# A change to a kernel

A Trainium2 kernel in raw Bass. Each change is traced through the code before it is run; then its result is given, and at the end why.

## The inputs

From the reference program:

~~~python
kernel_name = 'mk_recurrent_d2_jaxref_r4_34e7bc'
~~~

The reference program's inputs, by name, type and shape:

~~~text
L0_attn_x: float32 [1, 4096, 256]
L0_attn_log_A_real: float32 [256, 64]
L0_attn_A_imag: float32 [256, 64]
L0_attn_C_re: float32 [256, 64]
L0_attn_C_im: float32 [256, 64]
L0_attn_log_dt: float32 [256]
L0_attn_D: float32 [256]
L0_attn_ln_w: float32 [256]
L0_attn_ln_b: float32 [256]
L0_ffn_weight: float32 [256, 256]
L0_ffn_disha: float32 [64, 256]
L1_attn_Wqkv: float32 [256, 768]
L1_attn_Wo: float32 [256, 256]
L1_attn_conv_w: float32 [256, 7]
L1_ffn_Wg: float32 [256, 32]
L1_ffn_W1: float32 [32, 256, 128]
L1_ffn_W2: float32 [32, 128, 256]
L1_ffn_W3: float32 [32, 256, 128]
L1_ffn_Ws1: float32 [256, 256]
L1_ffn_Ws2: float32 [256, 256]
L1_ffn_Ws3: float32 [256, 256]
~~~

## The kernel

This version passes the check below. Parts that the changes do not touch are left out, as marked.

~~~python
from contextlib import ExitStack
import concourse.bass as bass
from concourse import mybir
F32 = mybir.dt.float32
BF16 = mybir.dt.bfloat16
I32 = mybir.dt.int32
U32 = mybir.dt.uint32
ALU = mybir.AluOpType
ACT = mybir.ActivationFunctionType
AX_X = mybir.AxisListType.X
P = 128
T, D = 4096, 256
NC = T // P
NST = 64
GH = 8
# ... lines 16 to 23 left out
NJ = T // P
NH, DH = 8, 32
NE, TOPK = 32, 4
HM, HS = 128, 256
CAP = 4 * T * TOPK // NE
GT = 256
NTL = T * TOPK // P + NE
NGR = NTL // 2
SLOTS = NTL * P
SHIFTS = [64, 32, 16, 8, 4, 2, 1]
OFFSETS = [0] + [1 << i for i in range(12)]
RING = 4
# ... lines 36 to 44 left out
        self.eng, self.sem, self.n = eng, sem, 0
# ... lines 46 to 57 left out
    def sb(self, name, shape, dt=F32):
        return self.stack.enter_context(self.nc.sbuf_tensor(name, shape, dt, side=self.side))
    def ps(self, name, shape, dt=F32):
        return self.stack.enter_context(self.nc.psum_tensor(name, shape, dt))
    def sem(self, name):
        Core.used.append(self.nc.alloc_semaphore(name=name))
        return Core.used[-1]
# ... lines 65 to 81 left out
def clear_slots(sp, xs_dram, zero, cleared, first, last):
    ROWS = 1024
    for i in range(first, last):
        sp.dma_start(xs_dram[i * ROWS:(i + 1) * ROWS, :].rearrange("(p r) d -> p r d", p=P),
# ... lines 86 to 89 left out
def stage_norm_gate0_and_constants(nc, x, weight, disha, log_a_re, a_im, c_re, c_im, log_dt, ident, XN, G0, zero, xs_dram,
                                   g0_dram, turns, EAA, EAB, CM, MB, MI2, W4):
    KD = D // P
# ... lines 93 to 95 left out
    with Core(nc) as k:
# ... lines 97 to 101 left out
        zeroed, cleared, parked = k.sem("a_zeroed"), k.sem("a_cleared"), k.sem("a_parked")
# ... lines 103 to 125 left out
        with nc.Block() as block:
            @block.sync
            def _(sp):
# ... lines 129 to 139 left out
                clear_slots(sp, xs_dram, zero, cleared, 0, CLEARS_FIRST)
                sp.wait_ge(cleared, 16 * CLEARS_FIRST)
            @block.gpsimd
            def _(pool):
                link = Chain(pool, pool_link)
                make_identity(pool, link, ident[:])
# ... lines 146 to 204 left out
            def _(pe):
                pe.wait_ge(ident_ready, 1)
                pe.wait_ge(raw_in, 64)
                for i in range(4):
                    last = pe.transpose(btp[:, i, :], raw[i][:].rearrange("p g n -> p (g n)"), ident[:])
                last.then_inc(btp_ready, 1)
                pe.wait_ge(w_in, 48)
                for j in range(KD):
                    for d in range(KD):
                        last = pe.transpose(wt[:, d, j * P:(j + 1) * P], wraw[:, j, d * P:(d + 1) * P], ident[:])
                last.then_inc(wt_ready, 1)
                def transposes(c):
                    pe.wait_ge(xn_ready, c + 1)
                    for d in range(KD):
                        last = pe.transpose(tp[c % 2][:, d, :], XN[:, c, d * P:(d + 1) * P], ident[:])
# ... lines 220 to 338 left out
def stage_s4d_states(nc, d_skip, turns, EAA, EAB, CM, MB, MI2, ident, XN, Y, S, zero, xs_dram, v_dram, kp_dram):
    with Core(nc) as k:
# ... lines 341 to 349 left out
        V = [k.sb(f"c_v{b}", [P, 2, GH, P]) for b in two]
# ... lines 351 to 380 left out
        with nc.Block() as block:
            @block.gpsimd
            def _(pool):
# ... lines 384 to 392 left out
                pool.tensor_scalar(D2[:], D2[:], ident[:, P - 1:P], None, ALU.add).then_inc(d2_ready, 1)
            @block.vector
            def _(ve):
# ... lines 396 to 413 left out
                def powers(g):
# ... lines 415 to 421 left out
                    ve.tensor_tensor(V[b][:, 0, :, :], ea[:], co[b][:], ALU.mult).then_inc(v_half, 1)
                    ve.tensor_tensor(V[b][:, 1, :, :], ea[:], si[b][:], ALU.mult).then_inc(v_ready, 1)
# ... lines 424 to 499 left out
            def _(pe):
                def turn_powers(g):
                    pe.wait_ge(v_ready, g + 1)
                    for m in range(2 * GH):
# ... lines 504 to 506 left out
                        last = pe.transpose(vtp[:, n % 3, m % 4, :], V[g % 2][:, m // GH, m % GH, :], ident[:])
                        if m % 4 == 3:
                            last.then_inc(vtp_ready, 1)
                def taps(g):
# ... lines 511 to 514 left out
                    for h in range(GH):
                        k0 = 32 * (h % 4)
                        for r in range(2):
                            pe.matmul(ktp[k0:k0 + 2, h // 4, :], CM[:, g * GH + h, r, :], V[g % 2][:, r, h, :],
                                      start=(r == 0), stop=False)
                        last = pe.matmul(ktp[k0:k0 + 2, h // 4, :], D2[:, :, g * GH + h], ident[:], start=False, stop=True)
# ... lines 521 to 531 left out
                def turn_inputs(g):
# ... lines 533 to 535 left out
                    for a in range(2):
                        for r in range(2):
                            last = pe.transpose(bp[g % 2][:, r, 4 * a:4 * a + 4, :].rearrange("p h c -> p (h c)"),
                                                bts[g % 2][:, a, r, :], ident[:])
# ... lines 540 to 560 left out
            def _(sp):
# ... lines 562 to 577 left out
                for g in range(NG):
                    sp.wait_ge(v_ready, g + 1)
                    sp.dma_start(v_dram[g], V[g % 2][:].rearrange("p r h l -> p (r h l)")).then_inc(v_stored[g % 2], 16)
# ... lines 581 to 584 left out
                    clear_slots(sp, xs_dram, zero, cleared, min(CLEARS_FIRST + g, CLEARS_SECOND), min(CLEARS_FIRST + g + 1, CLEARS_SECOND))
# ... lines 586 to 590 left out
def toeplitz(kp_dram, g, i):
    return bass.AP(kp_dram.tensor, (i * P + g * GH) * 2 * P, [[1, P], [2 * P, GH], [1, P]])
def stage_scan_and_outputs(nc, x, ln_w, ln_b, W4, S, XN, Yt, G0, X, ident, g0_dram, v_dram, kp_dram):
    DEPTH = 4
    XPARTS = 4
    NE_ = NG - NN
    with Core(nc) as k:
# ... lines 598 to 611 left out
        rows_in, x_in, g_in = k.sem("e_rows_in"), *([k.sem(f"e_{n}_in{i}") for i in range(XPARTS)] for n in "xg")
# ... lines 613 to 617 left out
        with nc.Block() as block:
            @block.sync
            def _(sp):
                for n in range(NE_ + NG):
                    if n >= DEPTH:
                        old = n - DEPTH
                        if old < NE_:
                            sp.wait_ge(yt_ready, old + 1)
                        else:
                            sp.wait_ge(yv_ready, old - NE_ + 1)
# ... lines 628 to 634 left out
            def _(act):
                for dst, src in ((lw, ln_w), (lb, ln_b)):
                    act.dma_start(dst[:], src.partition_broadcast(P)).then_inc(rows_in, 16)
# ... lines 638 to 655 left out
            def _(pe):
# ... lines 657 to 680 left out
                def turn(g):
# ... lines 682 to 684 left out
                    for m in range(4):
                        last = pe.transpose(tr[g % 2][:, m // 2, 4 * (m % 2):4 * (m % 2) + 4, :].rearrange("p h c -> p (h c)"),
                                            zs[g % 2][:, m, :], ident[:])
# ... lines 688 to 698 left out
            def _(ve):
# ... lines 700 to 716 left out
                ve.wait_ge(rows_in, 32)
# ... lines 718 to 728 left out
def stage_mix0(nc, X, w_qkv, w_gate, ws1, ws2, ws3, ident, XN, G0, Y, XT, WQKV, WS, LG, zero, xs_dram, x1_dram,
               xn1_dram):
    DVE_SHARE = 2
    with Core(nc) as k:
# ... lines 733 to 738 left out
        x1_ready, xn1_ready, stored = k.sem("f_x1_ready"), k.sem("f_xn1_ready"), k.sem("f_stored")
# ... lines 740 to 748 left out
        def block_of(a, i):
            return a[:, bass.ds(i * BC, BC), :]
        def dram_block(a, i):
            return a[bass.ds(i * BC * P, BC * P), :].rearrange("(c s) d -> s c d", s=P)
# ... lines 753 to 759 left out
        with nc.Block() as block:
            @block.sync
            def _(sp):
# ... lines 763 to 767 left out
                clear_slots(sp, xs_dram, zero, cleared, CLEARS_SECOND, CLEARS)
                with sp.Fori(0, NBK) as i:
                    sp.wait_ge(xn1_ready, i + 1)
                    sp.wait_ge(xn1_scaled, i + 1)
                    sp.dma_start(dram_block(xn1_dram, i), block_of(XN, i)).then_inc(xn1_stored, 16)
# ... lines 773 to 775 left out
            def _(act):
# ... lines 777 to 780 left out
                with act.Fori(0, NBK) as i:
                    for j in range(BC):
                        c = i * BC + j
                        ins = act.activation(Y[:, c, :], Y[:, c, :], ACT.Identity, bias=shift[:, bass.ds(c, 1)],
                                             scale=rstd[:, bass.ds(c, 1)])
                    ins.then_inc(norm_ready, 1)
                with act.Fori(0, NBK) as i:
                    act.wait_ge(x1_ready, i + 1)
                    act.dma_start(dram_block(x1_dram, i), block_of(Y, i)).then_inc(stored, 16)
# ... lines 790 to 801 left out
                act.wait_ge(stored, 16 * NBK)
            @block.tensor
            def _(pe):
# ... lines 805 to 816 left out
                for i in range(NBK):
                    for half in range(2):
# ... lines 819 to 824 left out
                        for d in range(D // P):
                            for u in range(2):
                                last = pe.transpose(tp[half][:, d, u * P:(u + 1) * P],
                                                    XN[:, BC * i + 2 * half + u, d * P:(d + 1) * P], ident[:])
# ... lines 829 to 833 left out
                for j in range(NJ // LQ):
                    last = pe.transpose(LG[j // LQ][:, j % LQ * P:(j % LQ + 1) * P], LT[:, j, :], ident[:])
# ... lines 836 to 879 left out
def token_rows(a, j):
    return a.rearrange("(p j) d -> p j d", j=NJ)[:, bass.ds(j, 1), :].rearrange("p a d -> p (a d)")
# ... lines 882 to 893 left out
def stage_projections_and_routing(nc, ident, XT, WQKV, LG, WS, conv_w, xn1_dram, z_dram, conv_dram, xs_dram, Q, K, V, KVB,
                                  WK, SIDX, GIDX, EXP, SH, MASK):
    KD = D // P
# ... lines 897 to 902 left out
    with Core(nc) as k:
# ... lines 904 to 912 left out
        OH, G1 = K[:, 0:TOPK, :, :], K[:, 0:5, :, :].rearrange("p h j e -> p (h j) e")
        A, B, FRESH = (K[:, n, :, :].rearrange("p j e -> p (j e)") for n in (4, 5, 6))
        SL, E = K[:, 6, :, :], K[:, 6, :, :]
        M8, IF, W4 = K[:, 7, :, 0:8], K[:, 7, :, 8:16], K[:, 7, :, 16:16 + TOPK]
        I8 = K[:, 7, :, 24:32].bitcast(U32)
        total, POS, KEPT = k.sb("h_total", [P, NJ]), K[:, 7, :, 20:20 + TOPK], K[:, 7, :, 8:8 + TOPK]
# ... lines 919 to 946 left out
        def by_head(a):
            return a.rearrange("p (h d) -> p h d", h=NH)
        with nc.Block() as block:
            @block.sync
            def _(sp):
                sp.dma_start(cw[:], conv_w.rearrange("(m c) t -> c m t", c=P)).then_inc(cw_in, 16)
                for j in range(RING):
                    sp.dma_start(xr[j][:], token_rows(xn1_dram, j)).then_inc(row_in[j], 16)
                for j in range(RING, SENT_EARLY):
                    sp.wait_ge(sent[j % RING], 16 * TOPK * (j // RING))
                    sp.dma_start(xr[j % RING][:], token_rows(xn1_dram, j)).then_inc(row_in[j % RING], 16)
            @block.gpsimd
            def _(pool):
# ... lines 960 to 972 left out
                pool.memset(KVB[:], 0.0).then_inc(blank, 1)
                link(pool.memset(SH[:], 0.0))
                link(pool.affine_select(out=SH[:], in_=SH[:], compare_op=ALU.not_equal, fill=1.0, base=-SHIFTS[0],
                                        pattern=[[1, P + SHIFTS[0]]], channel_multiplier=-1))
                link(pool.memset(MASK[:], 0.0))
                for s, o in enumerate(OFFSETS):
                    link(pool.affine_select(out=MASK[:, s, :], in_=MASK[:, s, :], compare_op=ALU.is_ge, fill=-FAR,
                                            base=-o, pattern=[[1, NJ]], channel_multiplier=NJ))
                pool.wait_ge(routed, 1)
                for j in range(SENT_EARLY):
                    pool.wait_ge(row_in[j % RING], 16 * (j // RING) + 16)
                    for n in range(TOPK):
                        pool.indirect_dma_start(xs_dram, bass.IndirectOffsetOnAxis(SIDX[:, j, n:n + 1], 0),
                                                xr[j % RING][:], None, bounds_check=SLOTS - 1, oob_is_err=False
                                                ).then_inc(sent[j % RING], 16)
                for b in range(RING):
                    pool.wait_ge(sent[b], 16 * TOPK * len(range(b, SENT_EARLY, RING)))
            @block.tensor
            def _(pe):
                def turn_values(j):
# ... lines 993 to 995 left out
                    for m in range(KD):
                        last = pe.transpose(vtp[j % 2][:, m, :], vs[j % 2][:, m * P:(m + 1) * P], ident[:])
# ... lines 998 to 1021 left out
                def sums(j):
# ... lines 1023 to 1025 left out
                    for m in range(KD):
                        last = pe.matmul(kv[m][:, 0:P], fk[b][:, m * P:(m + 1) * P], V[:, 4 * m:4 * m + 4, j, :],
# ... lines 1028 to 1076 left out
            def _(act):
# ... lines 1078 to 1081 left out
                for j in range(NJ):
                    b = j % 2
                    act.wait_ge(qv_ready, j + 1)
                    act.copy(Q[:, :, j, :], by_head(qvp[b][:, 0:D])).then_inc(q_taken, 1)
# ... lines 1086 to 1088 left out
                    act.copy(V[:, :, j, :], by_head(qvp[b][:, D:2 * D])).then_inc(v_taken, 1)
# ... lines 1090 to 1104 left out
                def send_z(j):
                    act.wait_ge(zs_ready, j + 1)
                    act.dma_start(token_rows(z_dram, j), zs[j % 2][:]).then_inc(z_stored[j % 2], 16)
                def send_conv(n):
                    m, i = n // NCB, n % NCB
                    act.wait_ge(conv_ready, n + 1)
                    act.dma_start(conv_dram[:, m, CB * i:CB * i + CB, :], ca[n % 2][:]).then_inc(conv_stored[n % 2], 16)
# ... lines 1112 to 1118 left out
                for u in range(NJ // 2):
                    for j in (2 * u, 2 * u + 1):
                        act.wait_ge(k_ready, j + 1)
                        act.copy(K[:, :, j, :], by_head(kgp[j % 2])).then_inc(k_taken, 1)
# ... lines 1123 to 1142 left out
            def _(ve):
# ... lines 1144 to 1148 left out
                def over_choices(a):
                    return a.unsqueeze(1).to_broadcast([P, TOPK, NJ, NE])
# ... lines 1151 to 1167 left out
                tt(OH, over_choices(ie[:].unsqueeze(1).to_broadcast([P, NJ, NE])),
                   IF[:, :, 0:TOPK].rearrange("p j n -> p n j").unsqueeze(3).to_broadcast([P, TOPK, NJ, NE]), ALU.is_equal)
                a3 = by_expert(A).rearrange("p e j -> p j e")
                tt(a3, OH[:, 0, :, :], OH[:, 1, :, :], ALU.add)
                for n in range(2, TOPK):
# ... lines 1173 to 1193 left out
                link(ve.tensor_copy(SIDX[:], POS[:]))
# ... lines 1195 to 1201 left out
                tt(W4, M8[:, :, 0:TOPK], top.to_broadcast([P, NJ, TOPK]), ALU.subtract)
# ... lines 1203 to 1206 left out
                link(ve.tensor_copy(GIDX[:], POS[:]))
# ... lines 1208 to 1211 left out
                link(ve.tensor_copy(EXP[:], ex[:]))
# ... lines 1213 to 1215 left out
                tt(WK[:], W4, KEPT[:], ALU.mult)
                tt(WK[:], WK[:], total[:].unsqueeze(2).to_broadcast([P, NJ, TOPK]), ALU.mult)
# ... lines 1218 to 1233 left out
                        ins = ve.scalar_tensor_tensor(ca[n % 2][:], v, w, ca[n % 2][:], ALU.mult, ALU.add)
                    ins.then_inc(conv_ready if o == KCONV - 1 else tapped, 1)
                def gates(u, m):
                    n, own = KD * u + m, th[u % 2][:, m, :]
                    ve.wait_ge(th_ready, n + 1)
                    ve.scalar_tensor_tensor(own, own, 1.0, hp[m][:, 0, :], ALU.add, ALU.mult).then_inc(half_gate, 1)
                    ve.wait_ge(half_gate, n + 1)
                    ve.tensor_tensor(own, own, hp[m][:, 1, :], ALU.mult).then_inc(gate_ready, 1)
                def add_keys(j):
                    ve.wait_ge(fk_ready, j + 1)
                    if j == 1:
                        link(ve.tensor_tensor(fs[:], fk[0][:], fk[1][:], ALU.add))
                    elif j > 1:
                        link(ve.tensor_tensor(fs[:], fs[:], fk[j % 2][:], ALU.add))
                def smaller(j):
                    ve.wait_ge(k_taken, j + 1)
                    if j >= 2:
                        ve.wait_ge(fk_ready, j - 1)
                    ve.tensor_scalar(by_head(low[j % 2][:]), K[:, :, j, :], 0.0, None, ALU.min).then_inc(low_ready, 1)
                def features(j):
                    b = j % 2
                    ve.wait_ge(ex_ready, j + 1)
                    if j == 0:
                        ve.wait_ge(vt_ready, NJ)
                    if j >= 2:
                        ve.wait_ge(kv_done, j - 1)
                    ve.scalar_tensor_tensor(by_head(fk[b][:]), K[:, :, j, :], 0.0, by_head(low[b][:]), ALU.max, ALU.add
                                            ).then_inc(fk_ready, 1)
                    add_keys(j)
                done = 0
                for u in range(NJ // 2):
                    smaller(2 * u)
                    smaller(2 * u + 1)
                    for j in (2 * u, 2 * u + 1):
                        if u:
                            gates(u - 1, j % 2)
                        upto = len(taps) * (j + 1) // NJ
                        for n, o in taps[done:upto]:
                            tap(n, o)
                        done = upto
                        features(j)
                ve.sem_inc(fs_ready, 1)
                for m in range(KD):
                    gates(NJ // 2 - 1, m)
                ve.wait_ge(kv_done, NJ + 1)
                ve.wait_ge(blank, 1)
                for h in range(NH):
# ... lines 1281 to 1287 stand in the diff
    STEPS = 2 * NO
    NEAR = OFFSETS.index(NJ)
    HALF = NJ // 2
# ... lines 1291 to 1302 stand in the diff
    hidden_step = [max(gate_step[g] - 3, gate_step[g - 2] + 1 if g >= 2 else 0) for g in range(NGR)]
    turn_step, move_step = [], []
    for g in range(NGR):
        turn_step.append(max(gate_step[g] - 6, move_step[g - 1] if g else 0))
        move_step.append(max(turn_step[g], hidden_step[g - 2] if g >= 2 else 0))
    silu_step = [max(gate_step[g] - 2, hidden_step[g]) for g in range(NGR)]
    def due(steps, t):
        return [g for g in range(NGR) if steps[g] == t]
    def half_step(n):
        u = n // 2
        return STEPS * (u // 14) + NO * (u // 7 % 2) + 2 * (u % 7)
    HALVES = 2 * 14 * NH
    with Core(nc) as k:
        PR = [k.sb(f"j_pr{i}", [P, NJ, DH]) for i in range(NPR)]
        prod, acc = k.sb("j_prod", [P, NJ, DH]), k.sb("j_acc", [P, NJ, DH])
# ... lines 1318 to 1325 stand in the diff
        gate = [k.sb(f"j_gate{b}", [P, GT]) for b in range(2)]
        ob = [k.sb(f"j_ob{b}", [P, 2, D]) for b in range(2)]
        tp, op = k.ps("j_tp", [P, KD, GT]), k.ps("j_op", [P, 2, D])
        hp = [k.ps(f"j_hp{b}", [P, 2, GT]) for b in range(2)]
        slot = [k.ps(f"j_slot{i}", [P, HALF, DH]) for i in range(NSLOT)]
        SC = k.ps("j_sc", [P, NO, NJ])
        wa_in, x_in = ([k.sem(f"j_{n}_in{b}") for b in range(2)] for n in ("wa", "x"))
        wb_in = [k.sem(f"j_wb_in{r}") for r in range(RING)]
        tp_ready, xT_ready, h_ready, th_ready = (k.sem(f"j_{n}_ready") for n in ("tp", "xT", "h", "th"))
        gate_ready, o_ready, ob_ready = (k.sem(f"j_{n}") for n in ("gated", "o", "ob"))
        stored = [k.sem(f"j_stored{b}") for b in range(2)]
        ring = range(RING)
        xr = [ob[b // 2][:, b % 2, :] for b in ring]
        row_in = [k.sem(f"j_row_in{b}") for b in ring]
        sent, scattered = [k.sem(f"j_sent{b}") for b in ring], k.sem("j_scattered")
        vl, led = k.sem("j_vl"), k.sem("j_led")
        moved, taken, wrapped = (k.sem(f"j_{n}") for n in ("moved", "taken", "wrapped"))
        shifted, exped, weighed, folded = (k.sem(f"j_{n}") for n in ("shifted", "exped", "weighed", "folded"))
        def columns(hf):
            return slice(HALF * hf, HALF * hf + HALF)
        with nc.Block() as block:
            @block.sync
            def _(sp):
                def load_tokens(g, b, first):
                    if not first:
                        sp.wait_ge(tp_ready, g - 1)
                    sp.dma_start(xs[b][:], xs_dram[bass.ds(g * GT, GT), :].rearrange("(t p) d -> p t d", p=P)
                                 ).then_inc(x_in[b], 16)
                def load_weights(g, r, first):
                    b = r % 2
                    e = [sp.value_load(EXP[0:1, bass.ds(2 * g + t, 1)], min_val=0, max_val=NE - 1) for t in range(2)]
                    if first < 2:
                        sp.wait_ge(h_ready, g - 1)
                    for t in range(2):
                        for i, w in enumerate((w1, w3)):
                            sp.dma_start(WA[b][:, t, i, :, :], w[bass.ds(e[t], 1)].rearrange("e (p k) n -> p (e k) n", k=KD)
                                         ).then_inc(wa_in[b], 16)
                    if first < 1:
                        sp.wait_ge(o_ready, g - RING + 1)
                    for t in range(2):
                        sp.dma_start(WB[r][:, t, :], w2[bass.ds(e[t], 1)].rearrange("e p n -> p (e n)")
                                     ).then_inc(wb_in[r], 16)
                for n, j in enumerate(range(SENT_EARLY, NJ)):
                    if n >= RING:
                        sp.wait_ge(sent[n % RING], 16 * TOPK * (n // RING))
                    sp.dma_start(xr[n % RING], token_rows(xn1_dram, j)).then_inc(row_in[n % RING], 16)
                sp.wait_ge(scattered, 1)
# ... lines 1373 to 1377 left out
                with sp.Fori(1, NGR // RING - 1) as i:
# ... lines 1379 to 1381 left out
                for g in range(NGR - RING, NGR):
                    load_weights(g, g % RING, 0)
                    if g + 2 < NGR:
                        load_tokens(g + 2, g % 2, False)
            @block.tensor
            def _(pe):
                def transposes(g):
# ... lines 1389 to 1392 left out
                    for t in range(2):
                        for d in range(KD):
                            last = pe.transpose(tp[:, d, t * P:(t + 1) * P], xs[b][:, t, d:D:KD], ident[:])
                    last.then_inc(tp_ready, 1)
                def hidden(g):
# ... lines 1398 to 1402 left out
                    for i in range(2):
                        for t in range(2):
                            own = slice(t * P, (t + 1) * P)
                            for d in range(KD):
                                last = pe.matmul(hp[b][:, i, own], WA[b][:, t, i, d, :], xT[b][:, d, own],
                                                 start=(d == 0), stop=(d == KD - 1))
                    last.then_inc(h_ready, 1)
                def outputs(g):
# ... lines 1411 to 1415 left out
                    for t in range(2):
                        last = pe.matmul(op[:, t, :], gate[b][:, t * P:(t + 1) * P], WB[r][:, t, :], start=True, stop=True)
                    last.then_inc(o_ready, 1)
                def move(n):
                    u, hf = n // 2, n % 2
                    h, src, i = u // 14, (K, V)[u // 7 % 2], u % 7
# ... lines 1422 to 1426 left out
                    pe.matmul(slot[n % NSLOT][:], SH[:, SHIFTS[0] - (1 << i):SHIFTS[0] - (1 << i) + P], src[:, h, columns(hf), :],
# ... lines 1428 to 1432 left out
                for t in range(STEPS * NH + TAIL):
# ... lines 1434 to 1443 left out
            def _(act):
# ... lines 1445 to 1447 left out
                def keep_wrap(h, which):
# ... lines 1449 to 1451 left out
                    act.copy(lead[which][:, HALF:HALF + NJ, :], (K, V)[which][:, h, :, :]).then_inc(led, 1)
# ... lines 1453 to 1458 left out
                    act.wait_ge(h_ready, g + 1)
                    if g >= 2:
                        act.wait_ge(gate_ready, g - 1)
                    act.activation(th[g % 2][:], hp[g % 2][:, 0, :], ACT.Silu).then_inc(th_ready, 1)
                def move_out(g):
                    act.wait_ge(o_ready, g + 1)
                    if g >= 2:
                        act.wait_ge(stored[g % 2], 16 * (g // 2))
                    act.copy(ob[g % 2][:], op[:]).then_inc(ob_ready, 1)
                def store(g):
                    act.wait_ge(ob_ready, g + 1)
                    act.dma_start(o_dram[g * GT:(g + 1) * GT, :].rearrange("(t p) d -> p t d", p=P), ob[g % 2][:]
                                  ).then_inc(stored[g % 2], 16)
                act.preload_act_table(ACT.Exp)
                for t in range(STEPS * NH + TAIL):
                    h, s = (t - 1) // STEPS, (t - 1) % STEPS
                    if h < NH and s % NO == 0 and t >= 1:
                        keep_wrap(h, s // NO)
                    if h < NH and s == NO - 1 and t >= 1:
                        exponentials(h)
                    for g in due(gate_step, t - 1):
                        move_out(g)
                    for g in due(silu_step, t):
                        silu(g)
                    for g in due(gate_step, t - 1):
                        store(g)
                    for g in due(move_step, t):
                        move_xT(g)
                for b in range(2):
                    act.wait_ge(stored[b], 8 * NGR)
            @block.gpsimd
            def _(pool):
                for n, j in enumerate(range(SENT_EARLY, NJ)):
                    pool.wait_ge(row_in[n % RING], 16 * (n // RING) + 16)
                    for i in range(TOPK):
                        pool.indirect_dma_start(xs_dram, bass.IndirectOffsetOnAxis(SIDX[:, j, i:i + 1], 0),
                                                xr[n % RING], None, bounds_check=SLOTS - 1, oob_is_err=False
                                                ).then_inc(sent[n % RING], 16)
                for b in ring:
                    pool.wait_ge(sent[b], 16 * TOPK * len(range(SENT_EARLY + b, NJ, RING)))
                pool.sem_inc(scattered, 1)
                for h in range(NH):
                    for i in range(1, NO if h < NH - 1 else NO - BY_DVE):
                        n = NO * h + i
                        pool.wait_ge(weighed, n + 1)
                        if h or i > 1:
                            pool.wait_ge(folded, (NO - 1) * h + i - 1)
# ... lines 1506 to 1511 stand in the diff
                def gates(t):
                    for g in due(gate_step, t):
                        ve.wait_ge(th_ready, g + 1)
                        if g >= 2:
                            ve.wait_ge(o_ready, g - 1)
                        ve.tensor_tensor(gate[g % 2][:], th[g % 2][:], hp[g % 2][:, 1, :], ALU.mult
                                         ).then_inc(gate_ready, 1)
                def every(count):
                    return mx[:].unsqueeze(1).to_broadcast([P, count, NJ])
                def back(a, h, which, o):
                    return a[:, h, :, :] if o == 0 else lead[which][:, HALF - o:HALF - o + NJ, :]
                by_token = SC[:].rearrange("p s j -> p j s")
                for h in range(NH):
                    for pos, o in enumerate(ORDER):
                        s, q = OFFSETS.index(o), Q[:, h, :, :]
                        if o >= NJ:
                            for hf in range(2):
                                n = 28 * h + pos + hf
                                ve.wait_ge(moved, n + 1)
                                ve.tensor_tensor(prod[:, columns(hf), :], q[:, columns(hf), :], slot[n % NSLOT][:],
                                                 ALU.mult).then_inc(taken, 1)
                            ve.wait_ge(taken, 28 * h + pos + 2)
                        else:
                            if o == 1:
                                ve.wait_ge(wrapped, 2 * h + 1)
                                ve.wait_ge(led, 2 * h + 1)
                            link(ve.tensor_tensor(prod[:], q, back(K, h, 0, o), ALU.mult))
                        link(ve.tensor_reduce(SC[:, s, :], prod[:], AX_X, ALU.add))
                        gates(STEPS * h + pos)
                    link(ve.tensor_tensor(SC[:], SC[:], MASK[:], ALU.add))
                    link(ve.tensor_reduce(mx[:], by_token, AX_X, ALU.max))
                    ve.tensor_tensor(SC[:], SC[:], every(NO), ALU.subtract).then_inc(shifted, 1)
                    ve.wait_ge(exped, h + 1)
                    link(ve.tensor_reduce(mx[:], by_token, AX_X, ALU.add))
                    link(ve.reciprocal(mx[:], mx[:]))
                    link(ve.tensor_tensor(SC[:, 0:NEAR, :], SC[:, 0:NEAR, :], every(NEAR), ALU.mult))
                    link(ve.tensor_tensor(far[:], SC[:, NEAR:NO, :], every(NO - NEAR), ALU.mult))
                    for pos, o in enumerate(ORDER):
# ... lines 1550 to 1556 stand in the diff
                        if o >= NJ:
                            for hf in range(2):
                                n = 28 * h + 14 + pos + hf
                                ve.wait_ge(moved, n + 1)
                                ve.tensor_tensor(dst[:, columns(hf), :], slot[n % NSLOT][:], w[:, columns(hf), :],
                                                 ALU.mult).then_inc(taken, 1)
                            ve.wait_ge(taken, 28 * h + 14 + pos + 2)
                        else:
                            if o == 1:
                                ve.wait_ge(wrapped, 2 * h + 2)
                                ve.wait_ge(led, 2 * h + 2)
                            link(ve.tensor_tensor(dst[:], back(V, h, 1, o), w, ALU.mult))
                        ve.sem_inc(weighed, 1)
                        gates(STEPS * h + NO + pos)
                        if h == NH - 1 and pos == NO - BY_DVE + 1:
                            link(ve.tensor_tensor(prod[:], PR[(i - 1) % NPR][:], dst[:], ALU.add))
                        elif h == NH - 1 and pos > NO - BY_DVE + 1:
                            link(ve.tensor_tensor(prod[:], prod[:], dst[:], ALU.add))
# ... lines 1575 to 1581 stand in the diff
        wo = k.sb("m_wo", [P, KD, D])
        two, ring = range(2), range(RING)
        xr = [k.sb(f"m_xn{b}", [P, D]) for b in ring]
# ... lines 1585 to 1591 stand in the diff
        rz = [k.sb(f"m_rz{b}", [P, KD, 4]) for b in two]
        hs = [k.sb(f"m_h{b}", [P, D]) for b in two]
        hT = [k.sb(f"m_hT{b}", [P, KD, P]) for b in two]
        th = [k.sb(f"m_th{b}", [P, D]) for b in two]
        res = [k.sb(f"m_res{b}", [P, D]) for b in two]
        qp = [k.ps(f"m_qp{b}", [P, KD, P]) for b in two]
        lp = [k.ps(f"m_lp{b}", [P, KD, LW]) for b in two]
# ... lines 1599 to 1605 stand in the diff
        hT_ready, ap_ready, f_ready, th_ready = (k.sem(f"m_{n}_ready") for n in ("hT", "ap", "f", "th"))
        res_ready = k.sem("m_res_ready")
        def heads(a, j):
            return a[:, :, j, :]
        def by_head(a):
            return a[:].rearrange("p (h d) -> p h d", h=NH)
        def rows_of(eng, j):
            eng.wait_ge(rows_in[j % RING], 48 * (j // RING) + 48)
        with nc.Block() as block:
            @block.sync
            def _(sp):
                sp.dma_start(wo[:], w_o.rearrange("(k p) n -> p k n", p=P)).then_inc(wo_in, 16)
                def store(j, b):
                    sp.dma_start(token_rows(out[0], j), res[b][:]).then_inc(stored[b], 16)
                def load(j, r, first):
                    if not first:
                        sp.wait_ge(res_ready, j - RING + 1)
                        store(j - RING, r % 2)
                    for dst, src in ((zr, z_dram), (xr, xn1_dram), (x1, x1_dram)):
                        sp.dma_start(dst[r][:], token_rows(src, j)).then_inc(rows_in[r], 16)
                    sp.dma_start(cT[r][:], conv_dram[:, :, bass.ds(j, 1), :].rearrange("c m a p -> c m (a p)")
                                 ).then_inc(cT_in[r], 16)
                by_rings(sp, NJ, load)
                for j in range(NJ - RING, NJ):
                    sp.wait_ge(res_ready, j + 1)
                    store(j, j % 2)
                for b in two:
# ... lines 1633 to 1643 stand in the diff
            @block.tensor
            def _(pe):
                pe.wait_ge(wo_in, 16)
                def turn_features(j):
                    b = j % 2
                    pe.wait_ge(fq_ready, j + 1)
                    for d in range(KD):
                        last = pe.transpose(qp[b][:, d, :], fq[b][:, d * P:(d + 1) * P], ident[:])
                    last.then_inc(qp_ready, 1)
                def convolved_and_rows(j):
                    r, b = j % RING, j % 2
                    pe.wait_ge(cT_in[r], 16 * (j // RING) + 16)
                    if j >= 2:
                        pe.wait_ge(res_ready, j - 1)
                    for d in range(KD):
                        pe.matmul(ap[b][:], cT[r][:, d, :], wo[:, d, :], start=(d == 0), stop=False)
                    rows_of(pe, j)
                    pe.matmul(ap[b][:], ident[:], xr[r][:], start=False, stop=False)
                def linear(j):
                    b = j % 2
                    pe.wait_ge(fqT_ready, j + 1)
                    for m in range(KD):
                        last = pe.matmul(lp[b][:, m, :], fqT[b][:, m, :], KVB[:, m, :], start=True, stop=True)
                    last.then_inc(lp_ready, 1)
                def attended(j):
                    b = j % 2
                    pe.wait_ge(hs_ready, j + 1)
                    for d in range(KD):
                        last = pe.transpose(hp[b][:, d, :], hs[b][:, d * P:(d + 1) * P], ident[:])
                    last.then_inc(hp_ready, 1)
                    pe.wait_ge(hT_ready, j + 1)
                    for d in range(KD):
                        last = pe.matmul(ap[b][:], hT[b][:, d, :], wo[:, d, :], start=False, stop=(d == KD - 1))
                    last.then_inc(ap_ready, 1)
                for j in range(NJ + 1):
                    if j < NJ:
                        turn_features(j)
                    if j >= 1:
                        convolved_and_rows(j - 1)
                    if j < NJ:
                        linear(j)
                    if j >= 1:
                        attended(j - 1)
            @block.scalar
            def _(act):
                act.preload_act_table(ACT.Exp)
                def exp(j):
# ... lines 1691 to 1693 left out
                    act.activation(by_head(ex[b]), heads(Q, j), ACT.Relu, scale=-1.0).then_inc(min_ready, 1)
# ... lines 1695 to 1697 left out
                for j in range(NJ + 1):
# ... lines 1699 to 1703 left out
                    if j >= 1:
# ... lines 1705 to 1707 left out
                        act.wait_ge(f_ready, i + 1)
# ... lines 1709 to 1712 left out
            def _(ve):
# ... lines 1714 to 1720 left out
                def expert(j, n):
                    z = zr[j % RING]
                    return ve.scalar_tensor_tensor(z[:], gt[j % RING][:, n, :], WK[:, j, n:n + 1], z[:],
                                                   ALU.mult, ALU.add)
                def features(j):
                    b = j % 2
                    ve.wait_ge(ex_ready, j + 1)
                    ve.scalar_tensor_tensor(by_head(fq[b]), heads(Q, j), 0.0, by_head(ex[b]), ALU.max, ALU.add
                                            ).then_inc(fq_ready, 1)
                def attention_and_experts(j):
# ... lines 1731 to 1740 left out
                    ve.wait_ge(got[r], 16 * TOPK * (j // RING) + 16 * TOPK)
# ... lines 1742 to 1752 left out
                    ve.tensor_tensor(by_head(h), heads(K, j), by_head(h), ALU.add).then_inc(hs_ready, 1)
                    need(z2)
                    expert(j, TOPK - 1).then_inc(f_ready, 1)
                def gated(j):
# ... lines 1757 to 1762 left out
                    if j >= 2:
                        ve.wait_ge(stored[b], 16 * (j // 2))
# ... lines 1765 to 1773 left out
def gated_s4d_then_ripple_moe(nc, x, log_a_re, a_im, c_re, c_im, log_dt, d_skip, ln_w, ln_b, ffn_w, disha,
                              w_qkv, w_o, conv_w, w_gate, w1, w2, w3, ws1, ws2, ws3, out):
    g0_dram = nc.dram_tensor("gates", (P, NC, D), F32, kind="Internal").ap()
    v_dram = nc.dram_tensor("v_powers", (NG, P, 2 * GH * P), F32, kind="Internal").ap()
    kp_dram = nc.dram_tensor("padded_taps", (D, 2 * P), F32, kind="Internal").ap()
    x1_dram = nc.dram_tensor("x1", (T, D), F32, kind="Internal").ap()
    xn1_dram = nc.dram_tensor("xn1", (T, D), F32, kind="Internal").ap()
    z_dram = nc.dram_tensor("shared_out", (T, D), F32, kind="Internal").ap()
    conv_dram = nc.dram_tensor("convolved", (P, D // P, NJ, P), F32, kind="Internal").ap()
    xs_dram = nc.dram_tensor("slots_in", (SLOTS, D), F32, kind="Internal").ap()
    o_dram = nc.dram_tensor("slots_out", (SLOTS, D), F32, kind="Internal").ap()
    Core.used = []
    with Core(nc) as k:
        ident = k.sb("ident", [P, P])
        with Core(nc) as l0:
            zero = l0.sb("zero", [P, D])
            XN, G0 = l0.sb("XN", [P, NC, D]), l0.sb("G0", [P, NC, D])
            late = Core(nc, "right")
            logits = Core(nc)
            with Core(nc) as s4d:
                held = Core(nc, "right")
                S = held.sb("S", [P, NC, 2, P])
                W4 = held.sb("W4", [P, 2, 2, P])
                with Core(nc) as m:
                    turns = m.sb("turns", [P, P])
                    EAA, EAB = m.sb("EAA", [P, P, LA]), m.sb("EAB", [P, P, LB])
                    CM = m.sb("CM", [P, P, 2, 2])
                    MB, MI2 = m.sb("MB", [P, 2, P]), m.sb("MI2", [P, 2, P])
                    stage_norm_gate0_and_constants(nc, x, ffn_w, disha, log_a_re, a_im, c_re, c_im, log_dt, ident, XN, G0,
                                                   zero, xs_dram, g0_dram, turns, EAA, EAB, CM, MB, MI2, W4)
                    Y = G0[:].rearrange("p c d -> p (c d)").rearrange("p (g m n) -> p g m n", g=NG, m=4)
                    stage_s4d_states(nc, d_skip, turns, EAA, EAB, CM, MB, MI2, ident, XN, Y, S, zero, xs_dram, v_dram,
                                     kp_dram)
                X, G1 = s4d.sb("X", [P, NC, D]), s4d.sb("G1", [P, NC, D])
                stage_scan_and_outputs(nc, x, ln_w, ln_b, W4, S, XN, Y, G1, X, ident, g0_dram, v_dram, kp_dram)
                held.stack.close()
                XT = late.sb("XT", [P, D // P, NJ, P])
                WQKV = late.sb("WQKV", [P, D // P, 3 * D])
                WS = [late.sb(f"WS{n}", [P, D // P, HS]) for n in (1, 3, 2)]
                LG = [logits.ps(f"LG{n}", [P, 2 * D]) for n in range(2)]
                stage_mix0(nc, X, w_qkv, w_gate, ws1, ws2, ws3, ident, X, G1, XN, XT, WQKV, WS, LG, zero, xs_dram, x1_dram, xn1_dram)
        k.recycle()
        with Core(nc) as l1:
            WK = l1.sb("WK", [P, NJ, TOPK])
            SIDX, GIDX = l1.sb("SIDX", [P, NJ, TOPK], U32), l1.sb("GIDX", [P, NJ, TOPK], U32)
            EXP = l1.sb("EXP", [P, NTL], I32)
            SH, MASK = l1.sb("SH", [P, P + SHIFTS[0]]), l1.sb("MASK", [P, len(OFFSETS), NJ])
            KVB = l1.sb("KVB", [P, 2, P + 4])
            Q, K, V = (l1.sb(n, [P, NH, NJ, DH]) for n in "QKV")
            stage_projections_and_routing(nc, ident, XT, WQKV, LG, WS, conv_w, xn1_dram, z_dram, conv_dram, xs_dram, Q, K, V, KVB,
# ... lines 1824 to 1832 stand in the diff
        'L1_ffn_Ws3']
_OUTS = [((1, 4096, 256), 'float32')]
def kernel(**inputs):
    import numpy as _np
    import concourse.bacc as _bacc
    from concourse import mybir as _mybir
    from concourse.bass_utils import run_bass_kernel_spmd as _run
    nc = _bacc.Bacc("TRN2", target_bir_lowering=False, num_devices=1)
    arrays, args = {}, []
    for name in _INS:
        a = _np.ascontiguousarray(inputs[name])
        arrays[f"in_{name}_dram"] = a
        args.append(nc.dram_tensor(f"in_{name}_dram", a.shape, _mybir.dt.from_np(a.dtype), kind="ExternalInput").ap())
    for i, (shape, dtype) in enumerate(_OUTS):
        dt = _mybir.dt.from_np(_np.dtype(dtype))
        args.append(nc.dram_tensor(f"out_{i}_dram", shape, dt, kind="ExternalOutput").ap())
    gated_s4d_then_ripple_moe(nc, *args)
    r = _run(nc, [arrays], core_ids=[0])
    return r.results[0]["out_0_dram"]
~~~

## The check

Each version is built for the chip and then run in the instruction-level simulator with its race detector on. The run must end, and the outputs must be finite and agree with the reference within bounds. A version can fail by a data race, a semaphore race, a deadlock, NaN or inf, wrong values, a read of memory that it has not written, or a refusal by the build. The simulator fills memory that was never written with NaN and refuses most reads of bytes that still belong to an earlier tile.

## Change 1, to the kernel above

~~~diff
--- before.py
+++ after.py
@@ -1281,7 +1281,7 @@
                     m, q = h // 4, slice(DH * (h % 4), DH * (h % 4) + DH)
                     ve.tensor_copy(KVB[q, m, q], kv[m][q, q])
                     ve.tensor_copy(KVB[q, m, P + h % 4:P + h % 4 + 1], kv[m][q, P:P + 1])
-def stage_experts_and_attention(nc, w1, w2, w3, xn1_dram, xs_dram, o_dram, ident, SIDX, SH, MASK, EXP, Q, K, V):
+def stage_experts_and_attention(nc, w1, w2, w3, xn1_dram, xs_dram, o_dram, ident, SIDX, GIDX, SH, MASK, EXP, Q, K, V, GT0, got):
     KD = D // P
     NO = len(OFFSETS)
     ORDER = [32, 0, 64, 1, 128, 2, 256, 4, 512, 8, 1024, 16, 2048]
@@ -1291,12 +1291,12 @@
     NSLOT = 3
     NPR = 6
     TAIL = 6
-    BY_DVE = 4
+    BY_DVE = 7
     SCALE = float(DH) ** -0.5
     def elapsed(t):
         h, s = t // STEPS, t % STEPS
         return 54.0 * h + (2.5 * s if s <= NO else 2.5 * NO + 5.0 + 1.25 * (s - NO))
-    START, END = 44.0, elapsed(STEPS * NH - 1)
+    START, END = 44.0, elapsed(STEPS * NH - 1 - STEPS // 4)
     def gates_after(t):
         return min(NGR, max(0, 1 + int((elapsed(t) - START) * NGR / (END - START)))) if elapsed(t) >= START else 0
     gate_step = [next(t for t in range(STEPS * NH) if gates_after(t) > g or t == STEPS * NH - 1) for g in range(NGR)]
@@ -1318,8 +1318,8 @@
         lead = [k.sb(f"j_lead{i}", [P, HALF + NJ, DH]) for i in range(2)]
         mx = k.sb("j_mx", [P, NJ])
         far = k.sb("j_far", [P, NO - NEAR, NJ])
-        WA = [k.sb(f"j_wa{b}", [P, 2, 2, KD, HM]) for b in range(2)]
-        WB = [k.sb(f"j_wb{r}", [P, 2, D]) for r in range(RING)]
+        WA = [GT0[b][:].rearrange("p n d -> p (n d)").rearrange("p (t i k m) -> p t i k m", t=2, i=2, k=KD) for b in range(2)]
+        WB = [GT0[2 + r // 2][:, 2 * (r % 2):2 * (r % 2) + 2, :] for r in range(RING)]
         xs = [k.sb(f"j_xs{b}", [P, 2, D]) for b in range(2)]
         xT = [k.sb(f"j_xT{b}", [P, KD, GT]) for b in range(2)]
         th = [k.sb(f"j_th{b}", [P, GT]) for b in range(2)]
@@ -1506,6 +1506,13 @@
                         first = PR[(n - 1) % NPR] if i == 1 else acc
                         dst = K[:, h, :, :] if i == NO - 1 else acc[:]
                         pool.tensor_tensor(dst, first[:], PR[n % NPR][:], ALU.add).then_inc(folded, 1)
+                pool.wait_ge(o_ready, NGR)
+                for b in range(2):
+                    pool.wait_ge(stored[b], 8 * NGR)
+                for j in range(RING):
+                    for n in range(TOPK):
+                        pool.indirect_dma_start(GT0[j][:, n, :], None, o_dram,
+                                                bass.IndirectOffsetOnAxis(GIDX[:, j, n:n + 1], 0)).then_inc(got[j], 16)
             @block.vector
             def _(ve):
                 link = Chain(ve, vl)
@@ -1550,7 +1557,8 @@
                         i = NO * h + pos
                         if i >= NPR:
                             old = i - NPR
-                            ve.wait_ge(folded, (NO - 1) * (old // NO) + max(1, old % NO))
+                            by_pool = NO - 1 if old < NO * (NH - 1) else NO - BY_DVE - 1
+                            ve.wait_ge(folded, (NO - 1) * (old // NO) + max(1, min(old % NO, by_pool)))
                         w = far[:, OFFSETS.index(o) - NEAR, :] if o >= NJ else SC[:, OFFSETS.index(o), :]
                         w = w.unsqueeze(2).to_broadcast([P, NJ, DH])
                         dst = PR[i % NPR]
@@ -1575,7 +1583,7 @@
                 ve.wait_ge(folded, (NO - 1) * NH - BY_DVE)
                 for hf in range(2):
                     ve.tensor_tensor(K[:, NH - 1, columns(hf), :], acc[:, columns(hf), :], prod[:, columns(hf), :], ALU.add)
-def stage_mix1(nc, w_o, xn1_dram, x1_dram, z_dram, o_dram, conv_dram, ident, Q, K, KVB, WK, GIDX, out):
+def stage_mix1(nc, w_o, xn1_dram, x1_dram, z_dram, o_dram, conv_dram, ident, Q, K, KVB, WK, GIDX, gt, got, out):
     KD = D // P
     LW = P + 4
     with Core(nc) as k:
@@ -1585,7 +1593,6 @@
         x1 = [k.sb(f"m_x1{b}", [P, D]) for b in ring]
         zr = [k.sb(f"m_z{b}", [P, D]) for b in ring]
         cT = [k.sb(f"m_cT{b}", [P, KD, P]) for b in ring]
-        gt = [k.sb(f"m_gt{b}", [P, TOPK, D]) for b in ring]
         ex = [k.sb(f"m_ex{b}", [P, D]) for b in two]
         fq = [k.sb(f"m_fq{b}", [P, D]) for b in two]
         fqT = [k.sb(f"m_fqT{b}", [P, KD, P]) for b in two]
@@ -1599,7 +1606,7 @@
         hp = [k.ps(f"m_hp{b}", [P, KD, P]) for b in two]
         ap = [k.ps(f"m_ap{b}", [P, D]) for b in two]
         wo_in, cT_in = k.sem("m_wo_in"), [k.sem(f"m_cT_in{b}") for b in ring]
-        rows_in, got = [k.sem(f"m_rows_in{b}") for b in ring], [k.sem(f"m_got{b}") for b in ring]
+        rows_in = [k.sem(f"m_rows_in{b}") for b in ring]
         vl, stored = k.sem("m_vl"), [k.sem(f"m_stored{b}") for b in two]
         min_ready, ex_ready, fq_ready, qp_ready = (k.sem(f"m_{n}_ready") for n in ("min", "ex", "fq", "qp"))
         fqT_ready, lp_ready, hs_ready, hp_ready = (k.sem(f"m_{n}_ready") for n in ("fqT", "lp", "hs", "hp"))
@@ -1633,11 +1640,10 @@
                     sp.wait_ge(stored[b], 8 * NJ)
             @block.gpsimd
             def _(pool):
-                for j in range(NJ):
+                for j in range(RING, NJ):
                     b = j % RING
-                    if j >= RING:
-                        pool.wait_ge(got[b], 16 * TOPK * (j // RING))
-                        pool.wait_ge(f_ready, j - RING + 1)
+                    pool.wait_ge(got[b], 16 * TOPK * (j // RING))
+                    pool.wait_ge(f_ready, j - RING + 1)
                     for n in range(TOPK):
                         pool.indirect_dma_start(gt[b][:, n, :], None, o_dram,
                                                 bass.IndirectOffsetOnAxis(GIDX[:, j, n:n + 1], 0)).then_inc(got[b], 16)
@@ -1824,9 +1830,9 @@
                                           WK, SIDX, GIDX, EXP, SH, MASK)
             late.stack.close()
             logits.stack.close()
-            stage_experts_and_attention(nc, w1, w2, w3, xn1_dram, xs_dram, o_dram, ident, SIDX, SH, MASK, EXP, Q, K, V)
-            stage_mix1(nc, w_o, xn1_dram, x1_dram, z_dram, o_dram, conv_dram, ident, Q, K, KVB, WK, GIDX,
-                       out)
+            GT0, got = [l1.sb(f"GT{b}", [P, TOPK, D]) for b in range(RING)], [l1.sem(f"got{b}") for b in range(RING)]
+            stage_experts_and_attention(nc, w1, w2, w3, xn1_dram, xs_dram, o_dram, ident, SIDX, GIDX, SH, MASK, EXP, Q, K, V, GT0, got)
+            stage_mix1(nc, w_o, xn1_dram, x1_dram, z_dram, o_dram, conv_dram, ident, Q, K, KVB, WK, GIDX, GT0, got, out)
 _INS = ['L0_attn_x', 'L0_attn_log_A_real', 'L0_attn_A_imag', 'L0_attn_C_re', 'L0_attn_C_im', 'L0_attn_log_dt',
         'L0_attn_D', 'L0_attn_ln_w', 'L0_attn_ln_b', 'L0_ffn_weight', 'L0_ffn_disha', 'L1_attn_Wqkv', 'L1_attn_Wo',
         'L1_attn_conv_w', 'L1_ffn_Wg', 'L1_ffn_W1', 'L1_ffn_W2', 'L1_ffn_W3', 'L1_ffn_Ws1', 'L1_ffn_Ws2',
~~~

### Trace

1. The diff, hunk by hunk.
   - `stage_experts_and_attention` gains `GIDX`, `GT0` and `got`.
   - `BY_DVE` goes from 4 to 7, and `END` from step 207 to step 201. This moves `gate_step` and the steps derived from it.
   - `WA` and `WB` become views of `GT0`.
   - Pool gains waits on `o_ready` and `stored`, then 16 gathers into `GT0[0..3]`, incrementing `got[0..3]`.
   - The vector wait on `folded` is capped by `by_pool`.
   - `stage_mix1` takes `gt` and `got` as arguments and drops its own. Its Pool loop starts at `RING`.
   - The caller allocates `GT0` and `got` in `l1`.

2. The fold split. NO = 13, NH = 8. For h = 7 Pool runs `range(1, 13 - 7)`, so i = 1..5, consuming pos 0..5. The vector engine starts at `pos == NO - BY_DVE + 1` = 7 with `PR[(i - 1) % NPR]` (pos 6) and `dst` (pos 7), then adds pos 8..12. Together this is 6 + 7 = 13 terms, each counted once. `folded` ends at 12·7 + 5 = 89, and the tail waits for `(NO - 1) * NH - BY_DVE` = 96 − 7 = 89. The totals meet exactly.

3. Can the ring wait deadlock or come too early?
   - Head 7 has i = 91 + pos.
   - Pos 0: old = 85, in head 6. by_pool = 12, and the wait is 72 + 7 = 79.
   - Pos 6: old = 91, remainder 0, wait 85. That is the fold reading pos 0 and pos 1.
   - Pos 8: old remainder 2, wait 86. Pos 11: remainder 5, wait 89.
   - Pos 12: remainder 6, capped at 5, wait 89. Uncapped it would ask for 90, which Pool never gives before the end.
   - Pool's fifth fold needs `weighed` ≥ 97, which pos 5 has already given, so 89 is reachable.

4. The slot reused at pos 12 is 103 % 6 = 1, the slot of pos 6 (97 % 6). Its reader is the vector add at pos 7, not Pool. That add is wrapped in `link(...)`, and several further linked ops follow before pos 12. The body of `Chain` is left out, but linked ops are how every dependent pair on this engine is ordered here. The pos 6 write itself is covered by `ve.wait_ge(taken, 28 * h + 14 + pos + 2)` before the pos 7 add.

5. Is `prod` free from pos 7 on? Its other use is the query-key half of a head. The last linked `tensor_reduce` of head 7 reads it before the softmax. The weighting half writes only `dst`. Pool's `acc` is separate, and `dst = K[...]` happens only for i = 12, so head 7 leaves its sum in `acc`. The tail adds `acc` and `prod`. Nothing overlaps.

6. Gate schedule. NTL = 160 and NGR = 80. elapsed(201) = 378 + 32.5 + 5 + 7.5 = 423, so the rate is 80/379 = 0.2111 per unit, against 80/386.5 = 0.2070. The largest step increase is s = 13→14, 6.25 units, or 1.32 gates, so never three in one step. `gate_step[g - 2] + 1 <= gate_step[g]` therefore holds, and `hidden_step` stays at or before the gate.

7. Could s = 13 and s = 14 together hold three gates? Their span is 8.75 units = 1.85 gates, so at most two. For h = 1 the scaled times at s = 12, 13, 14 are 8.44, 8.97, 10.29: none, then two. The old rate gives 8.28, 8.80, 10.09, the same pattern. h = 7 gives 76.83, 77.36, 78.68: one and one. Last gate: elapsed ≥ 418.3, which is t = 198. By induction `move_step[g] <= hidden_step[g]`, since `turn_step` is bounded by the previous move and `gate_step` never decreases. The order inside the TensorE step loop is left out. For h = 1 and h = 7 the schedule has no denser grouping than before in these windows.

8. Views. `GT0[b]` is [128, 4, 256], 1024 elements. The split t=2, i=2, k=2 leaves m = 128 = HM, so `WA[b][:, t, i, d, :]` is [128, 128]. `WB[r]` is `GT0[2 + r // 2]` at rows 0:2 or 2:4: r = 0, 1 in `GT0[2]`, r = 2, 3 in `GT0[3]`. No two weights share bytes, and `WB[r][:, t, :]` is [128, 256].

9. Space. Old `WA` was 2 × 4096 B and `WB` 4 × 2048 B, 16384 B in all. `GT0` is 4 × 4096 B, also 16384 B. In `stage_mix1` the removed `gt` was 16384 B as well. Both stages are unchanged in total. `GT0` is taken after `stage_projections_and_routing` has returned, so it sits on top of the `l1` tensors. Four semaphores replace four.

10. Early gathers against weights. Pool waits for `o_ready` = 80, raised on the last matmul of each `outputs(g)`. The Trainium skill's TensorE page says matmuls start and complete in program order, so every `hidden` and every earlier `outputs` read of `WA` and `WB` has ended. Weight DMAs must precede the matmuls that use them. Those waits are in left-out lines, but `wa_in` and `wb_in` are still incremented as before. No load comes after g = 79.

11. Early gathers against `o_dram`. Stores alternate `stored[g % 2]`, 40 each, so 640 = `8 * NGR` in total. Pool waits for both at 640. The Trainium skill's DMA page requires the full increment before a DMA reads what another wrote. A full total with nothing further outstanding gives that. ScalarE waits on the same values, and two waiters are harmless.

12. Does Pool's new tail block anyone? The vector engine's last need from Pool is `folded` 89, issued before the new waits. `scattered` is also earlier. TensorE's outputs and ScalarE's stores depend on gates, not on Pool's tail. There is no cycle.

13. Operands. `GIDX[:, j, n:n + 1]` was written in the routing stage by `link(ve.tensor_copy(GIDX[:], POS[:]))`, and it lives in `l1`. The gather form is the one `stage_mix1` uses. Destination `GT0[j][:, n, :]` is [128, 256] for token group j.

14. Suppose gathers were still in flight when the block ends. Their bytes belong to `l1`, so `m_` buffers do not overlay them. `o_dram` is not written again. The first reader waits `got[r]` ≥ 64 for j = 0..3, met by four gathers × 16. For j = 4, Pool waits `got[0]` ≥ 64 and `f_ready` ≥ 1, then adds up to 128, and the reader asks for 64 + 64 = 128. Last trip j = 31: Pool waits 64·7 = 448 and `f_ready` ≥ 28, the reader 512. Each threshold is the total of all increments issued so far, so no partial completions can satisfy it.

15. Would a stage exit reset `got`? `Core`'s exit is left out. The printed clearing call is `k.recycle()`, which stands before `l1` is opened, so `got` is allocated after it and no printed line clears it between the two stages.

16. Weighing. No fault follows from the printed lines. The riskiest new access is the gather into the aliased weight bytes, closed by `pool.wait_ge(o_ready, NGR)`, with its DRAM source closed by `pool.wait_ge(stored[b], 8 * NGR)`. Remaining doubt is in the unseen TensorE step order and in how the stage boundary treats DMAs in flight. The forecast is that it passes.

Verdict before the run: it passes the check (chance of passing: 87 in 100).

### Result

The version passed the check. It also gave the right result on a Trainium2 chip.

## Why change 1 passed

A near version deadlocked:

~~~text
DeadlockException: Deadlock detected!
simulate(): machine quiescent with 5 timeline(s) still parked — deadlock:
  The program has branches, so an instruction said to be still to come may never run.
  Core 0: DVE is stuck at I-13161 (EventSemaphore, just before kernel.py:1568): j_folded (Sem185) is 89 and must be >= 90. Everything found on this core that adds to it has run; PL I-11559 (TensorTensor, kernel.py:1508) is the last in program order.
[cut]
~~~

From that version to this one:

~~~diff
--- before.py
+++ after.py
@@ -1558,5 +1558,6 @@
                         if i >= NPR:
                             old = i - NPR
-                            ve.wait_ge(folded, (NO - 1) * (old // NO) + max(1, old % NO))
+                            by_pool = NO - 1 if old < NO * (NH - 1) else NO - BY_DVE - 1
+                            ve.wait_ge(folded, (NO - 1) * (old // NO) + max(1, min(old % NO, by_pool)))
                         w = far[:, OFFSETS.index(o) - NEAR, :] if o >= NJ else SC[:, OFFSETS.index(o), :]
                         w = w.unsqueeze(2).to_broadcast([P, NJ, DH])
~~~

The easiest place to break is the vector engine's reuse of the `PR` ring in the last head. With `BY_DVE = 7`, Pool runs `range(1, NO - BY_DVE)` there, so i = 1..5, and `folded` ends at 12·7 + 5 = 89. At pos 12 the ring index is 103, so `old` = 97 = 13·7 + 6. The old expression `max(1, old % NO)` asks for 84 + 6 = 90. The new line `max(1, min(old % NO, by_pool))` has `by_pool` = 13 − 7 − 1 = 5 and asks for 89.

The near version lacks only that cap. Its message matches: `j_folded` is 89 and must be >= 90, with the Pool TensorTensor the last in program order that adds to it.

The cap gives up no needed order. Pool never reads the pos 6 product. The vector engine reads it in the linked add at pos 7, before pos 12 overwrites slot 103 % 6 = 97 % 6 = 1. With `BY_DVE = 4` the cap would be 8, above remainder 6, so the old expression was satisfiable in the kernel before the change.

The rule comes from the code and the message: a wait may not exceed the increments its producer issues.

The trace in hindsight. The forecast was right. Step 3 decided it: 90 uncapped, 89 capped, 89 given; the message shows the same pair. Step 4 says linked ops are "how every dependent pair on this engine is ordered here"; false, the halves of `prod` and `dst` are ordered by `taken`, and the softmax hand-off by `shifted` and `exped`. Step 5 says "The weighting half writes only `dst`"; in head 7 the adds from pos 7 also write `prod`. The other numbers recount correctly. Step 4 (`Chain`), step 6 to 7 (TensorE order), step 10 (weight waits) and step 15 (`Core` exit, the body of `recycle`) rested on left-out lines. The simulator pass settles those doubts for the checker; the chip run gave the right result once.

To carry over. When work is moved from one engine to another by changing a split constant, recompute every wait on the shrunken producer's semaphore at its last trips against the new final count, and check which engine now reads each reused slot.
